# A change to a kernel

A Trainium2 kernel in Tile for eight cores. Each change is traced through the code before it is run; then its result is given, and at the end why.

## The inputs

From the reference program:

~~~python
kernel_name = 'mk_adaln_d1_jaxref_r4_a8c630'
_drawn_inputs = setup_float32
def setup_float32(seed: int=0):
    np.random.seed(seed)
    _w = jnp.asarray
    def _L0_attn_setup():
        import jax, jax.numpy as jnp
        import numpy as np
        B, S, DIM = (2, 512, 256)
        H, DH = (16, 64)
        WIN = 128
        key = jax.random.key(0)
        k1, k2, k3 = jax.random.split(key, 3)
        x = jax.random.normal(k1, (B, S, DIM), dtype=jnp.float32)
        Wqkv = jax.random.normal(k2, (DIM, 3 * H * DH), dtype=jnp.float32) * DIM ** (-0.5)
        Wout = jax.random.normal(k3, (H * DH, DIM), dtype=jnp.float32) * (H * DH) ** (-0.5)
        return {'x': x, 'Wqkv': Wqkv, 'Wout': Wout}
    _L0_attn_in = _L0_attn_setup()
    def _L0_ffn_setup():
        import math
        import jax, jax.numpy as jnp
        import numpy as np
        B, L, D, FF, E, K = (4, 512, 256, 1024, 8, 2)
        CAPACITY_FACTOR = 1.25
        T = B * L
        CAP = math.ceil(CAPACITY_FACTOR * T * K / E)
        key = jax.random.key(0)
        ks = jax.random.split(key, 7)
        return {'h': jax.random.normal(ks[0], (B, L, D), dtype=jnp.float32), 'gate_w': 0.02 * jax.random.normal(ks[1], (E, D), dtype=jnp.float32), 'gate_b': jnp.zeros((E,), dtype=jnp.float32), 'W1': 0.02 * jax.random.normal(ks[2], (E, D, FF), dtype=jnp.float32), 'b1': jnp.zeros((E, FF), dtype=jnp.float32), 'W2': 0.02 * jax.random.normal(ks[3], (E, FF, D), dtype=jnp.float32), 'b2': jnp.zeros((E, D), dtype=jnp.float32)}
    _L0_ffn_in = _L0_ffn_setup()
    _L0_c = _w((lambda *s: np.random.randn(*s).astype(np.float32) * 0.05)(2, 256))
    _L0_wmod = _w((lambda *s: np.random.randn(*s).astype(np.float32) * 0.05)(256, 6 * 256) * 256 ** (-0.5))
    _d = {'L0_attn_x': _L0_attn_in['x'], 'L0_attn_Wqkv': _L0_attn_in['Wqkv'], 'L0_attn_Wout': _L0_attn_in['Wout'], 'L0_ffn_gate_w': _L0_ffn_in['gate_w'], 'L0_ffn_gate_b': _L0_ffn_in['gate_b'], 'L0_ffn_W1': _L0_ffn_in['W1'], 'L0_ffn_b1': _L0_ffn_in['b1'], 'L0_ffn_W2': _L0_ffn_in['W2'], 'L0_ffn_b2': _L0_ffn_in['b2'], 'L0_c': _L0_c, 'L0_wmod': _L0_wmod}
    _x0 = _d['L0_attn_x']
    _d['L0_attn_x'] = jax.random.normal(jax.random.fold_in(jax.random.key(0), 1), (2, 2048, 256), dtype=_x0.dtype)
    del _x0
    return _d
def setup_float32(seed=0):
    import zlib
    import numpy as np
    out = dict(_drawn_inputs(seed))
    spreads = {'L0_ffn_gate_b': (0.0, 0.8), 'L0_ffn_b1': (0.0, 0.8), 'L0_ffn_b2': (0.0, 0.8)}
    factors = {'L0_ffn_gate_w': 5.811, 'L0_ffn_W1': 7.522, 'L0_ffn_W2': 6.024}
    for name, (base, spread) in spreads.items():
        noise = np.random.default_rng([zlib.crc32(name.encode()), seed]).standard_normal(out[name].shape)
        drawn = base * np.exp(spread * noise) if base else spread * noise
        out[name] = jnp.asarray(drawn.astype(out[name].dtype))
    for name, factor in factors.items():
        out[name] = (out[name] * factor).astype(out[name].dtype)
    return out
def setup_inputs():
    return {k: jnp.asarray(v).astype(jnp.bfloat16) for k, v in setup_float32(0).items()}
~~~

## The kernel

This version passes the check below. Parts that the changes do not touch are left out, as marked.

~~~python
import concourse.bass as bass
import concourse.tile as tile
from concourse import mybir
from concourse.replica_groups import get_cc_xor_peer_info
BF = mybir.dt.bfloat16
HF = mybir.dt.float16
F32 = mybir.dt.float32
U32 = mybir.dt.uint32
I32 = mybir.dt.int32
ACTF = mybir.ActivationFunctionType
ALU = mybir.AluOpType
AX = mybir.AxisListType
ENG = mybir.EngineType
CAP = 640.0
def input_shard_spec():
    return {
        "L0_attn_x": ("core_a", None, None),
        "L0_c": ("core_a", None),
    }
def kernel(tc, ins, outs):
    nc = tc.nc
    x = ins["L0_attn_x"]
# ... lines 23 to 29 left out
    with tc.sbuf_pool(name="const", bufs=1) as cp, tc.sbuf_pool(name="work", bufs=2) as wp, \
            tc.psum_pool(name="ps", bufs=1) as pp:
        bufs = {"s": 3, "a": 4, "acc": 1}
        def psum(tag, shape, dt, name):
            return pp.tile(shape, dt, name=name, tag=tag, bufs=bufs[tag])
        nc.scalar.preload_act_table_set("natural_log_exp_and_others")
        x_sb = cp.tile([128, 5, 256], BF, name="x_sb")
        hs = ((q_s * 4 + 15) % 16) * 128
        x_mine = lambda i: x[0, bass.ds(q_s * 512 + i * 256, 256), :].rearrange("(n p) d -> p n d", p=128)
        nc.sync.dma_start(out=x_sb[:, 1:3, :], in_=x_mine(0))
        nc.sync.dma_start(out=x_sb[:, 0, :], in_=x[0, bass.ds(hs, 128), :])
        nc.sync.dma_start(out=x_sb[:, 3:5, :], in_=x_mine(1))
        cT = cp.tile([128, 2], BF, name="cT")
        nc.scalar.dma_start(out=cT[:], in_=c[0, :].rearrange("(k p) -> p k", p=128))
        wmod_sb = cp.tile([128, 2, 1536], BF, name="wmod_sb")
        wmod_r = wmod[:, :].rearrange("(k p) e -> p k e", p=128)
        nc.scalar.dma_start(out=wmod_sb[:, :, 0:512], in_=wmod_r[:, :, 0:512])
        wqkv_sb = cp.tile([128, 2, 3072], BF, name="wqkv_sb")
        for j in (2, 1, 0):
            nc.sync.dma_start(out=wqkv_sb[:, :, j * 1024:(j + 1) * 1024],
                              in_=Wqkv[:, j * 1024:(j + 1) * 1024].rearrange("(k p) e -> p k e", p=128))
        nc.sync.dma_start(out=wmod_sb[:, :, 512:1536], in_=wmod_r[:, :, 512:1536])
        wout_sb = cp.tile([128, 8, 256], BF, name="wout_sb")
        nc.sync.dma_start(out=wout_sb[:], in_=Wout[:, :].rearrange("(k p) e -> p k e", p=128))
        gw8 = cp.tile([8, 256], BF, name="gw8")
        nc.sync.dma_start(out=gw8[:], in_=gate_w[:, :])
        gbias = cp.tile([128, 8], BF, name="gbias")
        nc.sync.dma_start(out=gbias[:], in_=gate_b[:].rearrange("(o e) -> o e", o=1).to_broadcast([128, 8]))
        b1n = cp.tile([128, 128], BF, name="b1n")
        nc.sync.dma_start(out=b1n[0:64, :], in_=b1[:, :].rearrange("e (f p) -> (e f) p", p=128))
        b2n = cp.tile([128, 256], BF, name="b2n")
        nc.vector.memset(b2n[:], 0.0)
        nc.sync.dma_start(out=b2n[0:8, :], in_=b2[:, :])
        w1_sb = cp.tile([128, 8, 2, 1024], BF, name="w1_sb")
        w2_sb = cp.tile([128, 8, 8, 256], BF, name="w2_sb")
        for e in range(8):
            nc.sync.dma_start(out=w1_sb[:, e], in_=W1[e].rearrange("(k p) f -> p k f", p=128))
            nc.sync.dma_start(out=w2_sb[:, e], in_=W2[e].rearrange("(k p) d -> p k d", p=128))
        order = tc.manual_schedule(engines={ENG.PE, ENG.DVE, ENG.Activation, ENG.Pool})
        order.__enter__()
        wz = cp.tile([128, 512], BF, name="wz")
        nc.vector.memset(wz[:], 0.0)
        wps_ = psum("s", [128, 512], F32, "warm")
        def warm(n):
            for i in range(n):
                nc.tensor.matmul(wps_[:], lhsT=wz[:, 0:128], rhs=wz[:], start=True, stop=True)
        warm(6)
        pid_v = nc.vector.partition_id()
        one_i = cp.tile([1, 2], I32, name="one_i")
        nc.vector.memset(one_i[:], 1)
        nc.vector.memset(one_i[:, 1:2], 256)
        ones_f = cp.tile([128, 128], F32, name="ones_f")
        nc.gpsimd.memset(ones_f[:], 1.0)
        ident = cp.tile([128, 128], F32, name="ident")
        nc.gpsimd.affine_select(out=ident[:], in_=ones_f[:], compare_op=ALU.is_equal, fill=0.0, base=0,
                                pattern=[[-1, 128]], channel_multiplier=1)
        ones_b = cp.tile([128, 128], BF, name="ones_b")
        nc.vector.memset(ones_b[:], 1.0)
        tri_b = cp.tile([128, 128], BF, name="tri_b")
        nc.gpsimd.affine_select(out=tri_b[:], in_=ones_b[:], compare_op=ALU.is_ge, fill=0.0, base=0,
                                pattern=[[1, 128]], channel_multiplier=-1)
        iota8 = cp.tile([128, 8], F32, name="iota8")
        nc.gpsimd.iota(iota8[:], pattern=[[1, 8]], base=0, channel_multiplier=0, allow_small_or_imprecise_dtypes=True)
        iotaS = cp.tile([128, 512], HF, name="iotaS")
        nc.gpsimd.iota(iotaS[:], pattern=[[1, 512]], base=1, channel_multiplier=0, allow_small_or_imprecise_dtypes=True)
        iota1 = cp.tile([128, 256], HF, name="iota1")
        nc.gpsimd.iota(iota1[:], pattern=[[1, 256]], base=1, channel_multiplier=0, allow_small_or_imprecise_dtypes=True)
        nc.gpsimd.memset(b1n[64:128, :], 0.0)
        ptab = cp.tile([128, 8], F32, name="ptab")
        nc.vector.memset(ptab[:], 1.0)
        nc.vector.memset(ptab[:, 0:1], 0.0)
        nc.vector.memset(ptab[:, 4:5], 0.0)
        flag = cp.tile([128, 1], F32, name="flag")
        nc.vector.tensor_copy(flag[:], ptab[:, bass.ds(pid_v, 1)])
        lt_i = cp.tile([128, 8, 8], F32, name="lt_i")
        nc.vector.memset(lt_i[:], 0.0)
        for j in range(1, 8):
            nc.vector.memset(lt_i[:, j, 0:j], 1.0)
        ltm = cp.tile([128, 8], F32, name="ltm")
        nc.vector.tensor_copy(ltm[:], lt_i[:].rearrange("p j r -> p (j r)")[:, bass.ds(pid_v * 8, 8)])
        fmask = cp.tile([128, 1], F32, name="fmask")
        nc.vector.tensor_scalar(out=fmask[:], in0=flag[:], scalar1=-1.0, scalar2=1e30, op0=ALU.add, op1=ALU.mult)
        one_c = cp.tile([128, 1], F32, name="one_c")
        nc.vector.memset(one_c[:], 1.0)
        zero8 = cp.tile([128, 8], F32, name="zero8")
        nc.vector.memset(zero8[:], 0.0)
        eps_t = cp.tile([128, 1], F32, name="eps_t")
        nc.vector.memset(eps_t[:], 1e-5)
        ident_h = cp.tile([128, 128], HF, name="ident_h")
        nc.vector.tensor_copy(ident_h[:], ident[:])
        ident_b = cp.tile([128, 128], BF, name="ident_b")
        nc.vector.tensor_copy(ident_b[:], ident[:])
        ce = cp.tile([128, 2], F32, name="ce")
        nc.scalar.activation(out=ce[:], in_=cT[:], func=ACTF.Exp, scale=-1.0)
        nc.vector.tensor_scalar(out=ce[:], in0=ce[:], scalar1=1.0, scalar2=None, op0=ALU.add)
        nc.vector.reciprocal(out=ce[:], in_=ce[:])
        sc = cp.tile([128, 2], F32, name="sc")
        nc.vector.tensor_tensor(out=sc[:], in0=cT[:], in1=ce[:], op=ALU.mult)
        scB = cp.tile([128, 2, 128], BF, name="scB")
        nc.vector.tensor_copy(scB[:], sc[:].unsqueeze(2).to_broadcast([128, 2, 128]))
        modT = cp.tile([128, 6, 2], F32, name="modT")
        def mod_cols(m0, m1):
            modp = psum(side[0], [128, 512], F32, "modp")
            for m in range(m0, m1):
                for k in range(2):
                    nc.tensor.matmul(modp[:, m:m + 1], lhsT=wmod_sb[:, k, m * 128:(m + 1) * 128], rhs=scB[:, k, 0:1],
                                     start=(k == 0), stop=(k == 1))
            yield
            nc.vector.tensor_copy(modT[:].rearrange("p a b -> p (a b)")[:, m0:m1], modp[:, m0:m1])
            yield
        sa, sb = modT[:, 0, :], modT[:, 3, :]
        ca1 = cp.tile([128, 2], F32, name="ca1")
        cb1 = cp.tile([128, 2], F32, name="cb1")
        side = ["a"]
        def mod_rows(gp, j, gi):
            for k in range(2):
                nc.tensor.matmul(gp[:, j * 256:(j + 1) * 256], lhsT=scB[:, k, :], rhs=wmod_sb[:, k, gi * 256:(gi + 1) * 256],
                                 start=(k == 0), stop=(k == 1))
        def gate(g, m):
            shape = list(m.shape)
            sg = wp.tile(shape, F32, name="sg%d" % shape[1], bufs=1)
            nc.vector.tensor_scalar(out=sg[:], in0=m, scalar1=0.0, scalar2=2.0, op0=ALU.is_ge, op1=ALU.mult)
            yield
            mag = wp.tile(shape, F32, name="mag%d" % shape[1], bufs=1)
            nc.vector.scalar_tensor_tensor(out=mag[:], in0=sg[:], scalar=-1.0, in1=m, op0=ALU.add, op1=ALU.mult)
            yield
            nc.vector.tensor_scalar(out=mag[:], in0=mag[:], scalar1=0.25, scalar2=None, op0=ALU.max)
            yield
            nc.vector.scalar_tensor_tensor(out=g, in0=sg[:], scalar=-1.0, in1=mag[:], op0=ALU.add, op1=ALU.mult)
            yield
        st1 = cp.tile([128, 5, 6], F32, name="st1")
        mv1 = cp.tile([128, 5, 2], F32, name="mv1")
        h_n = cp.tile([128, 5, 256], HF, name="h_n")
        hT = cp.tile([128, 2, 640], HF, name="hT")
        def stats1(blocks):
            for i in blocks:
                nc.vector.bn_stats(out=st1[:, i, :], in_=x_sb[:, i, :])
            for i in blocks:
                nc.vector.bn_aggr(out=mv1[:, i, :], in_=st1[:, i, :])
        rs1 = cp.tile([128, 5], F32, name="rs1")
        def rstd1(lo, hi):
            nc.scalar.activation(out=rs1[:, lo:hi], in_=mv1[:, lo:hi, 1], func=ACTF.Ln, bias=eps_t[:, 0:1])
            nc.scalar.activation(out=rs1[:, lo:hi], in_=rs1[:, lo:hi], func=ACTF.Exp, scale=-0.5)
        def norm1(i):
            nc.vector.tensor_scalar(out=h_n[:, i, :], in0=x_sb[:, i, :], scalar1=mv1[:, i, 0:1], scalar2=rs1[:, i:i + 1],
                                    op0=ALU.subtract, op1=ALU.mult)
        def scaled1(k, dst, src):
            if k == 0:
                nc.scalar.activation(out=dst, in_=src, func=ACTF.Identity, scale=ca1[:, k:k + 1], bias=sa[:, k:k + 1])
            else:
                nc.vector.tensor_scalar(out=dst, in0=src, scalar1=ca1[:, k:k + 1], scalar2=sa[:, k:k + 1], op0=ALU.mult, op1=ALU.add)
        def ln1(blocks):
            lo, hi = min(blocks), max(blocks) + 1
            stats1(blocks)
            yield
            rstd1(lo, hi)
            yield
            yield
            for i in blocks:
                norm1(i)
            yield
            i0, i1 = lo, hi
            for k in range(2):
                yield "psum"
                tp = psum(side[0], [128, 512], HF, "tp")
                for i in blocks:
                    nc.tensor.transpose(tp[:, (i - i0) * 128:(i - i0 + 1) * 128], h_n[:, i, k * 128:(k + 1) * 128], ident_h[:])
                dst, src = hT[:, k, i0 * 128:i1 * 128], tp[:, 0:(i1 - i0) * 128]
                yield
                scaled1(k, dst, src)
                yield
        def emit(g, n=1000):
            for _ in range(n):
                if next(g, "end") == "end":
                    return
        tps = {}
        def turned1(i):
            for k in range(2):
                tps[i, k] = psum("a", [128, 128], HF, "tp")
                nc.tensor.transpose(tps[i, k][:], h_n[:, i, k * 128:(k + 1) * 128], ident_h[:])
        def kept1(i):
            for k in range(2):
                scaled1(k, hT[:, k, i * 128:(i + 1) * 128], tps[i, k][:])
        stats1((1,))
        mc = mod_cols(0, 4)
        emit(mc, 1)
        rstd1(1, 2)
        emit(mc)
        nc.vector.tensor_scalar(out=ca1[:], in0=modT[:, 1, :], scalar1=1.0, scalar2=None, op0=ALU.add)
        stats1((2,))
        rstd1(2, 3)
        warm(3)
        norm1(1)
        turned1(1)
        nc.vector.bn_stats(out=st1[:, 0, :], in_=x_sb[:, 0, :])
        kept1(1)
        nc.vector.bn_aggr(out=mv1[:, 0, :], in_=st1[:, 0, :])
        rstd1(0, 1)
        warm(2)
        norm1(2)
        turned1(2)
        norm1(0)
        kept1(2)
        qT = cp.tile([128, 8, 512], HF, name="qT", tag="kq")
        kT = cp.tile([128, 8, 640], HF, name="kT", tag="kT")
        v_sb = cp.tile([128, 5, 16, 65], HF, name="v_sb")
        nc.gpsimd.memset(v_sb[:, :, :, 64:65], 1.0)
        nc.gpsimd.tensor_scalar(out=v_sb[:, 0, :, 64:65], in0=v_sb[:, 0, :, 64:65], scalar1=flag[:, 0:1], scalar2=None,
                                op0=ALU.mult)
        def v_half(j, hf):
            yield "psum"
            ps = psum(side[0], [128, 512], F32, "vps")
            for k in range(2):
                nc.tensor.matmul(ps[:], lhsT=hT[:, k, j * 128:(j + 1) * 128],
                                 rhs=wqkv_sb[:, k, 2048 + hf * 512:2048 + (hf + 1) * 512], start=(k == 0), stop=(k == 1))
            yield
            dst = v_sb[:, j, hf * 8:hf * 8 + 8, 0:64]
            src = ps[:].rearrange("p (h d) -> p h d", d=64)
            if j == 0 and hf == 0:
                nc.vector.tensor_scalar(out=dst, in0=src, scalar1=flag[:, 0:1], scalar2=None, op0=ALU.mult)
            elif j == 0:
                nc.scalar.activation(out=dst, in_=src, func=ACTF.Identity, scale=flag[:, 0:1])
            elif hf == 0:
                nc.vector.tensor_copy(dst, src)
            else:
                nc.scalar.copy(out=dst, in_=src)
            yield
        def qk_pair(hf, p):
            q0 = 256 * hf
            ps = psum("a", [128, 512], F32, "qps")
            for k in range(2):
                nc.tensor.matmul(ps[:, 0:256], lhsT=wqkv_sb[:, k, p * 128:(p + 1) * 128], rhs=hT[:, k, 128 + q0:384 + q0],
                                 start=(k == 0), stop=(k == 1))
            nc.scalar.copy(out=qT[:, p, q0:q0 + 256], in_=ps[:, 0:256])
            k0, k1 = (0, 384) if hf == 0 else (384, 640)
            ps = psum("a", [128, 512], F32, "kps")
            for k in range(2):
                nc.tensor.matmul(ps[:, 0:k1 - k0], lhsT=wqkv_sb[:, k, 1024 + p * 128:1024 + (p + 1) * 128], rhs=hT[:, k, k0:k1],
                                 start=(k == 0), stop=(k == 1))
            nc.vector.tensor_copy(kT[:, p, k0:k1], ps[:, 0:k1 - k0])
        rec_all = cp.tile([128, 2, 8, 2, 2], F32, name="rec_all")
        def attn_scores(hf, p):
            pss = [psum("s", [128, 512], F32, "sps%d" % h) for h in range(2)]
            for (j, i0, i1, s0) in ((0, 0, 1, 0), (1, 0, 2, 1), (2, 1, 2, 3)):
                for h in range(2):
                    r = slice(h * 64, h * 64 + 64)
                    nc.tensor.matmul(pss[h][:, s0 * 128:(s0 + i1 - i0) * 128],
                                     lhsT=kT[r, p, (2 * hf + j) * 128:(2 * hf + j + 1) * 128],
                                     rhs=qT[r, p, (2 * hf + i0) * 128:(2 * hf + i1) * 128], start=True, stop=True)
            pt = wp.tile([128, 2, 2, 2, 128], HF, name="pt", bufs=4)
            for h in range(2):
                nc.scalar.activation(out=pt[:, h].rearrange("p b c d -> p (b c d)"), in_=pss[h][:], func=ACTF.Exp, scale=0.125)
            for b in range(2):
                sgn = 1 if b == 0 else -1
                nc.gpsimd.affine_select(out=pt[:, :, :, b, :], in_=pt[:, :, :, b, :], compare_op=ALU.is_ge, fill=0.0,
                                        base=(-1 if b == 0 else 0), pattern=[[0, 2], [0, 2], [-sgn, 128]],
                                        channel_multiplier=sgn)
            return pt
        def attn_av(hf, p, pt):
# ... lines 289 to 296 left out
            o = wp.tile([128, 2, 128], HF, name="o", bufs=4)
# ... lines 298 to 300 left out
        def attn_tr(hf, p, o):
            tp = psum("a", [128, 256], HF, "otp")
            for i in range(2):
                nc.tensor.transpose(tp[:, i * 128:(i + 1) * 128], o[:, i, :], ident_h[:])
            oT = wp.tile([128, 256], HF, name="oT", bufs=4)
            nc.vector.tensor_copy(oT[:], tp[:])
            return oT
        def attn_proj(p, oT, acc):
            for i in range(2):
                nc.tensor.matmul(acc[:, i, :], lhsT=oT[:, i * 128:(i + 1) * 128], rhs=woutg[:, p, :],
                                 start=(p == 0 and i == 0), stop=(p == 7 and i == 1), skip_group_check=True)
        oks = {}
        def sums_in_range(hf):
            rec = rec_all[:, hf].rearrange("p a b c -> p (a b c)")
            cl = wp.tile([128, 32], F32, name="cl", bufs=1)
            nc.vector.tensor_scalar(out=cl[:], in0=rec, scalar1=1.0 / 32768.0, scalar2=64.0, op0=ALU.max, op1=ALU.min)
            yield
            eq = wp.tile([128, 32], F32, name="eq", bufs=1)
            nc.vector.tensor_tensor(out=eq[:], in0=cl[:], in1=rec, op=ALU.is_equal)
            yield "psum"
            ps = psum("a", [1, 32], F32, "okp")
            nc.tensor.matmul(ps[:], lhsT=one_c[:], rhs=eq[:], start=True, stop=True)
            yield
            ok = wp.tile([1, 1], I32, name="ok")
# ... lines 325 to 328 left out
        def attend_safe(hf, acc):
            bank, bank2 = [psum("s", [128, 512], F32, "bank%d" % i) for i in range(2)]
            ss = wp.tile([128, 512], F32, name="ss", tag="ohw", bufs=1)
            ptt = wp.tile([128, 512], HF, name="ptt", tag="ohw2", bufs=1)
            o = wp.tile([128, 2, 128], F32, name="so", tag="yb", bufs=1)
            col = wp.tile([128, 4], F32, name="col", bufs=1)
            mx, rc = col[:, 0:2], col[:, 2:4]
            nc.tensor.matmul(acc[:].rearrange("p a b -> p (a b)"), lhsT=wz[:, 0:128], rhs=wz[:], start=True, stop=True)
            qp = wp.tile([128, 256], HF, name="qp", bufs=1)
            kp = wp.tile([128, 384], HF, name="kp", bufs=1)
            vp = wp.tile([128, 3, 130], HF, name="vp", bufs=1)
            wo = wp.tile([128, 256], HF, name="wo", bufs=1)
            with tc.For_i(0, 8) as p:
# ... lines 342 to 345 left out
                for i in range(2):
                    kb = 2 * hf + i
                    for h in range(2):
                        r = slice(h * 64, h * 64 + 64)
                        nc.tensor.matmul((bank, bank2)[h][:, 0:256], lhsT=qp[r, i * 128:(i + 1) * 128],
                                         rhs=kp[r, i * 128:(i + 2) * 128], start=True, stop=True)
                    for h in range(2):
                        nc.vector.tensor_copy(ss[:, h * 256:h * 256 + 256], (bank, bank2)[h][:, 0:256])
                    s3 = ss[:].rearrange("p (h k) -> p h k", h=2)
                    if kb == 0:
                        nc.vector.tensor_scalar(out=s3[:, :, 0:128], in0=s3[:, :, 0:128], scalar1=fmask[:, 0:1], scalar2=None, op0=ALU.add)
                    for base, sgn in ((-1, 1), (128, -1)):
                        nc.gpsimd.affine_select(out=s3, in_=s3, compare_op=ALU.is_ge, fill=-1e30, base=base,
                                                pattern=[[0, 2], [sgn, 256]], channel_multiplier=-sgn)
                    nc.vector.tensor_reduce(out=mx, in_=s3, op=ALU.max, axis=AX.X)
                    nc.vector.tensor_scalar(out=mx, in0=mx, scalar1=-0.125, scalar2=None, op0=ALU.mult)
                    for h in range(2):
                        nc.scalar.activation(out=s3[:, h, :], in_=s3[:, h, :], func=ACTF.Exp, scale=0.125, bias=mx[:, h:h + 1])
# ... lines 364 to 377 left out
                for i in range(2):
                    nc.tensor.matmul(acc[:, i, :], lhsT=ptt[:, i * 128:(i + 1) * 128], rhs=wo[:],
                                     start=False, stop=True, skip_group_check=True)
        gwm = cp.tile([128, 2, 8], F32, name="gwm")
        cstB = cp.tile([128, 8], F32, name="cstB")
        sumB = cp.tile([128, 8], F32, name="sumB")
        b1f = cp.tile([128, 8, 8], F32, name="b1f")
        dgb = cp.tile([128, 2, 128], BF, name="dgb")
        cbR = cp.tile([128, 256], F32, name="cbR")
        sbR = cp.tile([128, 256], F32, name="sbR")
        woutg = cp.tile([128, 8, 256], HF, name="woutg")
        ga_b = cp.tile([128, 256], F32, name="ga_b")
        def prep_ga():
            yield "psum"
            yield from mod_cols(4, 12)
            nc.vector.tensor_scalar(out=cb1[:], in0=modT[:, 4, :], scalar1=1.0, scalar2=None, op0=ALU.add)
            yield "psum"
            gp = psum(side[0], [128, 512], F32, "gp")
            mod_rows(gp, 0, 2)
            mod_rows(gp, 1, 4)
            yield
            nc.vector.tensor_scalar(out=cbR[:], in0=gp[:, 256:512], scalar1=1.0, scalar2=None, op0=ALU.add)
            yield
            yield from gate(ga_b[:], gp[:, 0:256])
        def prep_sb():
            yield "psum"
            gp = psum(side[0], [128, 512], F32, "gp")
            mod_rows(gp, 0, 3)
            yield
            nc.vector.tensor_copy(sbR[:], gp[:, 0:256])
            yield
        def prep_gb():
            m = modT[:, 5, :]
            sg = wp.tile([128, 2], F32, name="gbs", bufs=1)
            gbc = wp.tile([128, 2], F32, name="gbc", bufs=1)
            nc.gpsimd.tensor_scalar(out=sg[:], in0=m, scalar1=0.0, scalar2=2.0, op0=ALU.is_ge, op1=ALU.mult)
            nc.gpsimd.tensor_scalar(out=sg[:], in0=sg[:], scalar1=-1.0, scalar2=None, op0=ALU.add)
            nc.gpsimd.tensor_tensor(out=gbc[:], in0=m, in1=sg[:], op=ALU.mult)
            nc.gpsimd.tensor_scalar(out=gbc[:], in0=gbc[:], scalar1=0.25, scalar2=None, op0=ALU.max)
            nc.gpsimd.tensor_tensor(out=gbc[:], in0=gbc[:], in1=sg[:], op=ALU.mult)
            for k in range(2):
                nc.gpsimd.tensor_scalar(out=dgb[:, k, :], in0=ident_b[:], scalar1=gbc[:, k:k + 1], scalar2=None, op0=ALU.mult)
        def prep_gate():
            gwTf = wp.tile([128, 2, 8], F32, name="gwTf", bufs=1)
            sbB = wp.tile([128, 2, 128], F32, name="sbB", bufs=1)
            nc.vector.tensor_copy(sbB[:], sb.unsqueeze(2).to_broadcast([128, 2, 128]))
            yield "psum"
            ps = psum(side[0], [128, 256], BF, "gwp")
            for k in range(2):
                nc.tensor.transpose(ps[:, k * 8:(k + 1) * 8], gw8[:, k * 128:(k + 1) * 128], ident_b[0:8, 0:8])
            nc.tensor.transpose(ps[:, 128:256], b1n[:], ident_b[:])
            yield
            nc.vector.tensor_copy(gwTf[:].rearrange("p a b -> p (a b)"), ps[:, 0:16])
            yield
            nc.vector.tensor_copy(b1f[:].rearrange("p a b -> p (a b)"), ps[:, 128:192])
            yield
            for k in range(2):
                nc.vector.tensor_scalar(out=gwm[:, k, :], in0=gwTf[:, k, :], scalar1=cb1[:, k:k + 1], scalar2=None, op0=ALU.mult)
            yield "psum"
            ps2 = psum(side[0], [128, 512], F32, "cstp")
            for k in range(2):
                nc.tensor.matmul(ps2[:, 0:8], lhsT=sbB[:, k, :], rhs=gwTf[:, k, :], start=(k == 0), stop=(k == 1))
            for k in range(2):
                nc.tensor.matmul(ps2[:, 8:16], lhsT=ones_f[:], rhs=gwm[:, k, :], start=(k == 0), stop=(k == 1))
            yield
            nc.vector.tensor_tensor(out=cstB[:], in0=ps2[:, 0:8], in1=gbias[:], op=ALU.add)
            nc.vector.tensor_copy(sumB[:], ps2[:, 8:16])
            yield
        x1 = cp.tile([128, 4, 256], F32, name="x1")
        mv2 = cp.tile([128, 4, 2], F32, name="mv2")
        rs2 = cp.tile([128, 4], F32, name="rs2")
        mb2 = cp.tile([128, 4], F32, name="mb2")
        h2b = cp.tile([128, 4, 256], BF, name="h2b")
        lg = cp.tile([128, 4, 8], F32, name="lg")
        def post(hf, acc):
            bl = slice(2 * hf, 2 * hf + 2)
            for i in range(2):
                nc.vector.tensor_tensor(out=x1[:, 2 * hf + i, :], in0=acc[:, i, :], in1=x_sb[:, 1 + 2 * hf + i, :], op=ALU.add)
                yield
            st = wp.tile([128, 2, 6], F32, name="st")
            for i in range(2):
                nc.vector.bn_stats(out=st[:, i, :], in_=x1[:, 2 * hf + i, :])
                yield
            for i in range(2):
                nc.vector.bn_aggr(out=mv2[:, 2 * hf + i, :], in_=st[:, i, :])
            yield "psum"
            tq = psum("a", [128, 512], F32, "tq")
# ... lines 465 to 469 left out
            x1T = wp.tile([128, 512], F32, name="x1T", bufs=1)
# ... lines 471 to 483 left out
            cs = wp.tile([128, 2, 8], F32, name="cs")
# ... lines 485 to 491 left out
        def modulate(i, how):
            hm_ = wp.tile([128, 256], F32, name="hmod", bufs=2)
# ... lines 494 to 508 left out
        m8 = cp.tile([128, 4, 8], F32, name="m8")
        ix = cp.tile([128, 4, 8], U32, name="ix")
        oh = cp.tile([128, 4, 3, 8], BF, name="oh")
        slot = cp.tile([128, 4, 2], F32, name="slot")
        prb = cp.tile([128, 4, 2], F32, name="prb")
        cca = cp.tile([128, 2, 3, 24], F32, name="cca")
        cc_ = [cca[:, h] for h in range(2)]
        inca = cp.tile([128, 2, 8], F32, name="inca")
        nb = [cp.tile([128, 2, 8], I32, name="nb%d" % h) for h in range(2)]
        done = set()
        def routing(hf):
            bl = slice(2 * hf, 2 * hf + 2)
            for i in range(2 * hf, 2 * hf + 2):
                nc.vector.max(out=m8[:, i, :], in_=lg[:, i, :])
            yield
            for i in range(2 * hf, 2 * hf + 2):
# ... lines 525 to 534 left out
            f = lambda i: oh[:, 2 * hf + i].rearrange("p c e -> p (c e)")
            nc.tensor.matmul(ps[:, 48:72], lhsT=ones_b[:], rhs=f(0), start=True, stop=False)
            nc.tensor.matmul(ps[:, 48:72], lhsT=ones_b[:], rhs=f(1), start=False, stop=True)
            nc.tensor.matmul(ps[:, 0:24], lhsT=tri_b[:], rhs=f(0), start=True, stop=True)
            nc.tensor.matmul(ps[:, 24:48], lhsT=ones_b[:], rhs=f(0), start=True, stop=False)
            nc.tensor.matmul(ps[:, 24:48], lhsT=tri_b[:], rhs=f(1), start=False, stop=True)
            yield
            cc = cc_[hf]
# ... lines 543 to 545 left out
            inc = inca[:, hf]
            nc.vector.tensor_scalar(out=nb[hf][:, 0, :], in0=n_e, scalar1=48.0, scalar2=None, op0=ALU.max)
            nc.vector.tensor_tensor_scan(out=inc, data0=n_e, data1=zero8[:], initial=0.0, op0=ALU.add, op1=ALU.add)
            yield
# ... lines 550 to 552 left out
        def places():
            nc.vector.tensor_tensor(out=inca[:], in0=inca[:], in1=cca[:, :, 2, 16:24], op=ALU.subtract)
            yield
            sl = wp.tile([128, 4, 8], F32, name="sl", bufs=1)
            nc.vector.tensor_tensor(out=sl[:].rearrange("p (h i) e -> p h i e", h=2), in0=cca[:, :, 0:2, 16:24],
                                    in1=inca[:].unsqueeze(2).to_broadcast([128, 2, 2, 8]), op=ALU.add)
            yield
            sl2 = wp.tile([128, 4, 2, 8], F32, name="sl2", bufs=1)
            nc.vector.tensor_tensor(out=sl2[:], in0=sl[:].unsqueeze(2).to_broadcast([128, 4, 2, 8]), in1=oh[:, :, 0:2, :], op=ALU.mult)
            yield
            nc.vector.tensor_reduce(out=slot[:], in_=sl2[:], op=ALU.add, axis=AX.X)
            yield
        def probs():
            ex = wp.tile([128, 4, 8], F32, name="ex", bufs=1)
# ... lines 567 to 571 left out
            se = wp.tile([128, 4, 1], F32, name="se", bufs=1)
# ... lines 573 to 578 left out
        ybT = [cp.tile([128, 2, 768], BF, name="ybT%d" % h) for h in range(2)]
        ytiles = []
        engs = {"pe": (nc.tensor, ENG.PE), "act": (nc.scalar, ENG.Activation), "dve": (nc.vector, ENG.DVE)}
        why = "constants, or counts and bases of 256 tokens"
        def y_psum(tag):
            y = psum(tag, [128, 2, 256], F32, "y_" + tag)
            nc.tensor.matmul(y[:].rearrange("p a b -> p (a b)"), lhsT=wz[:, 0:128], rhs=wz[:], start=True, stop=True)
            ytiles.append(y)
        chain = []
        waiting = []
        def fill(psum_ok=True):
            if waiting and not psum_ok:
                return
            waiting.clear()
            while chain:
                try:
                    if next(chain[0]):
                        waiting.append(1)
                    return
                except StopIteration:
                    chain.pop(0)
        late = {}
        jobs = [(h, e) for h in range(2) for e in range(8)]
        G = len(jobs)
        class Experts:
            def __init__(self, rates):
                self.rates = rates
                self.shp, self.ns, self.base, self.posr = {}, {}, {}, {}
                self.ohe, self.xg, self.hm = {}, {}, {}
            def load(self, hf):
                self.posr[hf] = wp.tile([128, 2, 8], F32, name="posr%d" % hf, bufs=1)
                oh2 = oh[:, 2 * hf:2 * hf + 2, 2, :]
                nc.vector.tensor_tensor(out=self.posr[hf][:], in0=cc_[hf][:, 0:2, 16:24], in1=oh2, op=ALU.mult)
                ld = lambda ap, et, lo, hi: nc.values_load_multi_w_load_instructions(
                    ap, engines=[et], min_val=lo, max_val=hi, skip_runtime_bounds_check_because=why)[1]
                self.ns[hf] = {key: ld(nb[hf][0:1, 0, :], engs[key][1], 1, 256) for key in ("dve", "pe", "act")}
                self.base[hf] = ld(nb[hf][0:1, 1, :], ENG.Activation, 0, 512)
                if hf == 1:
                    self.base7 = ld(nb[1][0:1, 1, 7:8], ENG.DVE, 0, 512)[0]
            def pick(self, g):
# ... lines 619 to 636 left out
                for i in range(2):
                    o = wp.tile([128, 256], BF, name="ohe%d" % i, bufs=3)
                    nc.vector.tensor_scalar(out=o[:].shape_from_register(sdve), in0=iota1[:].shape_from_register(sdve),
                                            scalar1=self.posr[hf][:, i, e:e + 1], scalar2=None, op0=ALU.is_equal)
                    self.ohe[g].append(o)
            def gather(self, g):
# ... lines 643 to 645 left out
                xg = wp.tile([128, 2, 256], BF, name="xg", bufs=3)
# ... lines 647 to 654 left out
            def rest(self, g, i):
                for _ in range(self.rates[jobs[g][0]][i]):
                    fill()
            def mm1(self, g, f0):
# ... lines 659 to 663 left out
                for f in (f0, f0 + 2):
                    on_act = f == f0
                    o = psum("s" if on_act else "a", [128, 2, 256], F32, "hps")
                    for j in range(2):
# ... lines 668 to 670 left out
                        if not on_act:
                            c0 = e * 8 + f + j
                            nc.tensor.matmul(o[:, j, :].shape_from_register(spe), lhsT=b1n[:],
                                             rhs=ident_b[:, c0:c0 + 1].to_broadcast([128, 256]).shape_from_register(self.shp["pe0", g]),
                                             start=False, stop=True)
                    m = wp.tile([128, 2, 256], BF, name="hm%d" % f, bufs=2)
                    if on_act:
# ... lines 678 to 680 left out
                    else:
                        nc.vector.tensor_scalar(out=m[:].shape_from_register(sdve2), in0=o[:].shape_from_register(sdve2),
                                                scalar1=0.0, scalar2=None, op0=ALU.max)
                    self.rest(g, 0 if on_act else 1)
                    hm += [m[:, 0, :], m[:, 1, :]]
            def y(self, g, k):
                return ytiles[g % 2][:, k, :]
            def bias2(self, g, k, y):
                e = jobs[g][1]
                nc.tensor.matmul(y.shape_from_register(self.shp["pe", g]), lhsT=b2n[:, k * 128:(k + 1) * 128],
                                 rhs=ident_b[:, e:e + 1].to_broadcast([128, 256]).shape_from_register(self.shp["pe0", g]),
                                 start=True, stop=False)
            def mm2(self, g, k):
                e = jobs[g][1]
                spe, hm, y = self.shp["pe", g], self.hm[g], self.y(g, k)
                self.bias2(g, k, y)
                for f in range(8):
                    nc.tensor.matmul(y.shape_from_register(spe), lhsT=w2_sb[:, e, f, k * 128:(k + 1) * 128],
                                     rhs=hm[f].shape_from_register(spe), start=False, stop=(f == 7))
                self.rest(g, 2)
            def store(self, g):
                hf, e = jobs[g]
                nc.scalar.copy(out=ybT[hf][:, :, bass.ds(self.base[hf][e], 256)], in_=ytiles[g % 2][:])
            def last(self):
                y1 = psum("s", [128, 512], F32, "ylast")
                ys = ytiles[1][:, 0, :], y1[:, 0:256]
                spe, hm = self.shp["pe", 15], self.hm[15]
                nc.tensor.matmul(y1[:], lhsT=wz[:, 0:128], rhs=wz[:], start=True, stop=True)
                for k in range(2):
                    self.bias2(15, k, ys[k])
# ... lines 711 to 715 left out
                    else:
                        nc.vector.tensor_copy(ybT[1][:, 1, bass.ds(self.base7, 256)], ys[1])
            def step(self, g, mid=lambda: None):
                if g + 2 < G:
                    self.pick(g + 2)
# ... lines 721 to 733 left out
        every = cp.tile([128, 8, 16], F32, name="every")
        cw = cp.tile([128, 4, 2], F32, name="cw")
        def exchange_counts():
            cnt2 = cp.tile([128, 16], F32, name="cnt2")
            nc.vector.tensor_tensor(out=cnt2[:], in0=cc_[0][:, 2, 0:16], in1=cc_[1][:, 2, 0:16], op=ALU.add)
            with tc.collective(replica_groups=[list(range(8))], shared_outs=[every[:]], sems=1) as cc:
                (recv,) = cc.sems
                inc = cc.remote_dma_broadcast_einops(every[:], cnt2[:], remote_sem=recv, repeat="R p f -> S p R f")
                cc.wait_inc(recv, inc, acquire=[every[:]])
            yield
        def keep_weights():
            base = cp.tile([128, 16], F32, name="base")
            ev2 = cp.tile([128, 16, 8], F32, name="ev2")
# ... lines 747 to 751 left out
            base1 = cp.tile([128, 16], F32, name="base1")
            nc.vector.tensor_tensor(out=base1[:], in0=base[:], in1=cc_[0][:, 2, 0:16], op=ALU.add)
            pos = cp.tile([128, 4, 16], F32, name="pos")
# ... lines 755 to 766 left out
        ohT = [cp.tile([128, 4, 256], BF, name="ohT%d" % h) for h in range(2)]
        def slots(hf):
            if hf == 0:
                late["ohs"] = cp.tile([128, 2, 2, 2, 512], BF, name="ohs", tag="kT")
            ohs_ = late["ohs"]
            for i in range(2):
                for ch in range(2):
                    nc.gpsimd.tensor_scalar(out=ohs_[:, hf, i, ch, :], in0=iotaS[:], scalar1=slot[:, 2 * hf + i, ch:ch + 1], scalar2=None,
                                            op0=ALU.is_equal)
            yield
        def diagonals(hf):
            if hf == 0:
                late["diag"] = wp.tile([128, 4, 2, 128], BF, name="diag", tag="ohw", bufs=1)
            diag = late["diag"]
            for i in range(2):
                for ch in range(2):
                    b = 2 * hf + i
                    nc.vector.tensor_scalar(out=diag[:, b, ch, :], in0=ident_b[:], scalar1=cw[:, b, ch:ch + 1], scalar2=None, op0=ALU.mult)
                yield
        def weights(hf):
# ... lines 787 to 797 left out
                    nc.vector.tensor_copy(ohT[hf][:, 0:2, :], wps[:])
                else:
                    nc.scalar.copy(out=ohT[hf][:, 2:4, :], in_=wps[:])
                yield
        combined = set()
        res = [cp.tile([128, 2, 256], BF, name="res%d" % h) for h in range(2)]
        combined = set()
        def combine(hf):
            yb = wp.tile([128, 4, 256], BF, name="yb", bufs=1)
            yts = [psum("a", [128, 2, 256], F32, "ytp") for _ in range(2)] if hf == 1 else [None, None]
            def turn(j, ks):
                if yts[j] is None:
                    yts[j] = psum("a", [128, 2, 256], F32, "ytp")
                for k in ks:
                    for s in range(2):
                        q = 2 * j + s
                        nc.tensor.matmul(yts[j][:, s, k * 128:(k + 1) * 128], lhsT=ybT[hf][:, k, q * 128:(q + 1) * 128], rhs=dgb[:, k, :],
                                         start=True, stop=True)
            def keep(j):
                if j == 0:
                    nc.vector.tensor_copy(yb[:, 0:2, :], yts[0][:])
                else:
                    nc.scalar.copy(out=yb[:, 2:4, :], in_=yts[1][:])
            def outcome(i):
                ps = psum("a", [128, 256], F32, "fps")
                for s in range(4):
                    nc.tensor.matmul(ps[:], lhsT=ohT[hf][:, s, i * 128:(i + 1) * 128], rhs=yb[:, s, :], start=(s == 0), stop=(s == 3))
                return ps
            def add(i, ps):
                nc.vector.tensor_tensor(out=res[hf][:, i, :], in0=ps[:], in1=x1[:, 2 * hf + i, :], op=ALU.add)
            if hf == 1:
                for k in range(2):
                    for j in range(2):
                        turn(j, (k,))
                warm(2)
                keep(0)
                keep(1)
                for i in range(2):
                    add(i, outcome(i))
                return
            for j in range(2):
                turn(j, (0, 1))
                yield
                keep(j)
                yield
            yield
            for i in range(2):
                ps = outcome(i)
                yield
                yield
                add(i, ps)
                if i == 1:
                    combined.add(hf)
                yield
        of = out[:, :, :].rearrange("b s d -> (b s) d").rearrange("(r i p) d -> p r i d", r=8, p=128)
        fins = {}
        def blank(hf):
            fin = fins[hf] = cp.tile([128, 2, 8, 256], BF, name="fin%d" % hf, tag="wqkv_sb" if hf == 0 else "kq")
            for i in range(2):
                nc.gpsimd.memset(fin[:, i, 1:8], 0.0)
        def send(cc, hf):
            fin = fins[hf]
            sems = cc.sems[2 * hf:2 * hf + 2]
            for arm in tc.SwitchCoreId([ENG.Pool]):
                r = arm.logical % 8
                peer = lambda a, b: get_cc_xor_peer_info(arm.logical - r + a, a ^ b, node_id_4=arm.node_id_4)
                if r == 0 and hf == 0:
                    cc.wait_entry_barrier(synchronizes=[fins[h][:, i, 1:8] for h in range(2) for i in range(2)])
                for i in range(2):
# ... lines 867 to 875 left out
            for i in range(2):
                nc.sync.dma_start(out=of[:, 1:8, 2 * hf + i, :], in_=fin[:, i, 1:8])
        emit(v_half(1, 0))
        emit(v_half(1, 1))
        turned1(0)
        kept1(0)
        for j in (2, 0):
            for h in range(2):
                emit(v_half(j, h))
        consts = {key: nc.values_load_multi_w_load_instructions(one_i[0:1, :], engines=[et], min_val=1, max_val=256,
                                                                skip_runtime_bounds_check_because=why)[1]
# ... lines 887 to 889 left out
        N = len(seq)
        def at(t, n, mid=lambda: None, first=lambda: None):
            ns = [n] * 4 if isinstance(n, int) else list(n)
            def rest(psum_ok=False):
                for _ in range(ns.pop(0)):
                    fill(psum_ok or t >= 9 or side[0] == "acc")
            def project(u):
                hf, p = seq[u]
                if p == 0:
                    accs[hf] = psum("acc", [128, 2, 256], F32, "acc")
                attn_proj(p, oTs.pop(u), accs[hf])
            if t + 1 < N:
                qk_pair(*seq[t + 1])
                if t == 11:
                    while chain:
                        fill()
                    project(7)
                    with tc.If(oks[0] < 128, preferred_fallthrough_block=True):
                        attend_safe(0, accs[0])
                    chain.extend([post(0, accs[0]), routing(0)])
                first()
                rest(True)
            if t - 2 in pts:
                os_[t - 2] = attn_av(*seq[t - 2], pts.pop(t - 2))
                rest()
            if t < N:
                pts[t] = attn_scores(*seq[t])
                rest()
            mid()
            if t - 3 in os_:
                oTs[t - 3] = attn_tr(*seq[t - 3], os_.pop(t - 3))
            if t - 4 in oTs:
                project(t - 4)
            rest(True)
        ex = Experts(((1, 2, 0), (1, 1, 0)))
        qk_pair(0, 0)
        side[0] = "acc"
        chain.extend([prep_ga(), ln1((3, 4)), v_half(3, 0), v_half(3, 1), v_half(4, 0), v_half(4, 1), prep_gate(), prep_sb()])
        for t in range(9):
            if t == 4:
                side[0] = "a"
            at(t, 1 if t < 6 else 2)
            if 2 <= t:
                nc.gpsimd.tensor_tensor(out=woutg[:, t - 2, :], in0=wout_sb[:, t - 2, :], in1=ga_b[:], op=ALU.mult)
        nc.gpsimd.tensor_tensor(out=woutg[:, 7, :], in0=wout_sb[:, 7, :], in1=ga_b[:], op=ALU.mult)
        while chain:
            fill()
        prep_gb()
        chain.append(sums_in_range(0))
        at(9, (0, 0, 0, 1))
        at(10, (1, 1, 1, 0))
        at(11, (2, 0, 1, 3))
        m0, m1 = modulate(0, "act"), modulate(1, "dve")
        at(12, (1, 1, 0, 2))
        emit(m1, 1)
        at(13, (2, 1, 1, 1), first=lambda: emit(m0, 2))
        emit(m0)
        at(14, (0, 0, 1, 3))
        def start():
            emit(m1)
            ex.load(0)
            ex.pick(0)
            ex.pick(1)
        at(15, (0, 0, 0), start)
        assert 0 in done
        while chain:
            fill()
        ex.gather(0)
        y_psum("a")
        at(16, 0)
        blank(0)
        ex.pick(2)
# ... lines 962 to 969 left out
        def guard():
            at(19, 0)
            emit(g1)
            with tc.If(oks[1] < 128, preferred_fallthrough_block=True):
                attend_safe(1, accs[1])
            blank(1)
            chain.extend([post(1, accs[1]), routing(1), modulate(2, "pool"), modulate(3, "act"), exchange_counts(), places(), probs(),
                          slots(0), slots(1)])
            fill()
            fill()
# ... lines 980 to 986 left out
        for g in range(6, 9):
            ex.step(g)
        chain.extend([keep_weights(), diagonals(0), weights(0), combine(0), diagonals(1), weights(1)])
        ex.step(9)
        ex.step(10)
        with tc.collective(replica_groups=[list(range(8))], shared_outs=[fins[h][:, i, 1:8] for h in range(2) for i in range(2)],
# ... lines 993 to 999 left out
            ex.store(14)
            while chain:
                fill()
            ex.last()
            emit(combine(1))
            send(cc, 1)
        order.__exit__(None, None, None)
~~~

## The check

Each version is built for the chip and then run in the instruction-level simulator with its race detector on. The run must end, and the outputs must be finite and agree with the reference within bounds. A version can fail by a data race, a semaphore race, a deadlock, NaN or inf, wrong values, a read of memory that it has not written, or a refusal by the build. The simulator fills memory that was never written with NaN and refuses most reads of bytes that still belong to an earlier tile. Tile gives a tile its slot at its first write; tiles of one tag take their slots in the order in which the code first writes them, while other ready work may be reordered; a deadlock over slots is found when the kernel is built.

## Change 1, to the kernel above

~~~diff
--- before.py
+++ after.py
@@ -70,9 +70,10 @@
         wz = cp.tile([128, 512], BF, name="wz")
         nc.vector.memset(wz[:], 0.0)
         wps_ = psum("s", [128, 512], F32, "warm")
-        def warm(n):
+        def warm(n, ps=None):
+            ps = ps or wps_
             for i in range(n):
-                nc.tensor.matmul(wps_[:], lhsT=wz[:, 0:128], rhs=wz[:], start=True, stop=True)
+                nc.tensor.matmul(ps[:], lhsT=wz[:, 0:128], rhs=wz[:], start=True, stop=True)
         warm(6)
         pid_v = nc.vector.partition_id()
         one_i = cp.tile([1, 2], I32, name="one_i")
@@ -148,14 +149,12 @@
         def gate(g, m):
             shape = list(m.shape)
             sg = wp.tile(shape, F32, name="sg%d" % shape[1], bufs=1)
-            nc.vector.tensor_scalar(out=sg[:], in0=m, scalar1=0.0, scalar2=2.0, op0=ALU.is_ge, op1=ALU.mult)
+            nc.vector.tensor_scalar(out=sg[:], in0=m, scalar1=0.0, scalar2=-0.5, op0=ALU.is_ge, op1=ALU.add)
             yield
             mag = wp.tile(shape, F32, name="mag%d" % shape[1], bufs=1)
-            nc.vector.scalar_tensor_tensor(out=mag[:], in0=sg[:], scalar=-1.0, in1=m, op0=ALU.add, op1=ALU.mult)
-            yield
-            nc.vector.tensor_scalar(out=mag[:], in0=mag[:], scalar1=0.25, scalar2=None, op0=ALU.max)
-            yield
-            nc.vector.scalar_tensor_tensor(out=g, in0=sg[:], scalar=-1.0, in1=mag[:], op0=ALU.add, op1=ALU.mult)
+            nc.vector.scalar_tensor_tensor(out=mag[:], in0=m, scalar=4.0, in1=sg[:], op0=ALU.mult, op1=ALU.mult)
+            yield
+            nc.vector.scalar_tensor_tensor(out=g, in0=mag[:], scalar=0.5, in1=sg[:], op0=ALU.max, op1=ALU.mult)
             yield
         st1 = cp.tile([128, 5, 6], F32, name="st1")
         mv1 = cp.tile([128, 5, 2], F32, name="mv1")
@@ -178,11 +177,17 @@
                 nc.scalar.activation(out=dst, in_=src, func=ACTF.Identity, scale=ca1[:, k:k + 1], bias=sa[:, k:k + 1])
             else:
                 nc.vector.tensor_scalar(out=dst, in0=src, scalar1=ca1[:, k:k + 1], scalar2=sa[:, k:k + 1], op0=ALU.mult, op1=ALU.add)
+        def stats34():
+            for i in (3, 4):
+                nc.vector.bn_stats(out=st1[:, i, :], in_=x_sb[:, i, :])
+                yield
+            for i in (3, 4):
+                nc.vector.bn_aggr(out=mv1[:, i, :], in_=st1[:, i, :])
+            yield
         def ln1(blocks):
             lo, hi = min(blocks), max(blocks) + 1
-            stats1(blocks)
-            yield
             rstd1(lo, hi)
+            yield
             yield
             yield
             for i in blocks:
@@ -829,7 +834,7 @@
                 for k in range(2):
                     for j in range(2):
                         turn(j, (k,))
-                warm(2)
+                warm(2, psum("s", [128, 512], F32, "warm2"))
                 keep(0)
                 keep(1)
                 for i in range(2):
@@ -924,7 +929,7 @@
         ex = Experts(((1, 2, 0), (1, 1, 0)))
         qk_pair(0, 0)
         side[0] = "acc"
-        chain.extend([prep_ga(), ln1((3, 4)), v_half(3, 0), v_half(3, 1), v_half(4, 0), v_half(4, 1), prep_gate(), prep_sb()])
+        chain.extend([prep_ga(), stats34(), ln1((3, 4)), v_half(3, 0), v_half(3, 1), v_half(4, 0), v_half(4, 1), prep_gate(), prep_sb()])
         for t in range(9):
             if t == 4:
                 side[0] = "a"
~~~

### Trace

1. Hunks in order.
 (a) `warm` gains `ps=None` and `ps = ps or wps_`; PSUM tag "s", 3 bufs.
 (b) `gate`: three Vector instructions instead of four; tiles `sg256` and `mag256`, PSUM tile `gp`, output `ga_b`.
 (c) New generator `stats34`: `st1`, `mv1`, `x_sb` blocks 3 and 4. `ln1` loses `stats1(blocks)` and one yield, and gains one yield after `rstd1`.
 (d) In `combine(1)`, `warm(2)` writes a new "s" tile, `warm2`, instead of `wps_`.
 (e) `stats34()` goes into the chain between `prep_ga()` and `ln1((3, 4))`.

2. Arithmetic of `gate`. The old code had sg = 2 or 0, sg-1 = s = ±1, mag = max(s·m, 0.25), g = s·mag. The new sg = [m>=0] - 0.5 = s/2. The new mag = (m·4)·(s/2) = 2|m|. The new g = max(2|m|, 0.5)·(s/2) = s·max(|m|, 0.25). For m = 0.1 both give 0.25; for m = -0.6 both give -0.6; for m = 0 both give +0.25. All factors are powers of two, so rounding does not move. The values are equal.

3. Operands of `gate`. `m` is `gp[:, 0:256]` in PSUM. The second instruction takes `in0=m` from PSUM and `in1=sg[:]` from SBUF, one PSUM tensor input; the Trainium skill's PSUM page warns only when both tensor inputs come from PSUM. The third takes `mag` and `sg`, both SBUF from partition 0, so no quadrant mismatch. `sg` is written by the first instruction before either read, and `mag` by the second. The shape [128, 256] F32 is unchanged.

4. Does `ga_b` still exist, in code order, before `woutg`? The first Pool read is `nc.gpsimd.tensor_tensor(out=woutg[:, t - 2, :], ... in1=ga_b[:])` after `at(2)`. With n = 1, `at(0)` calls `rest` three times (after qk, after scores, at the end), as does `at(1)`; `at(2)` calls it four times because 0 is in `pts`. That is 10 fills, all allowed since `side[0] == "acc"`.
 `prep_ga` by fill: 1 "psum", 2 modp matmuls, 3 copy, 4 `cb1` and "psum", 5 `mod_rows`, 6 `cbR`, 7 sg, 8 mag, 9 g. Previously g fell on fill 10, the last in time. It now comes one earlier, so `ga_b` is written before the read.

5. New chain after that. Fill 10: `gate` and `prep_ga` end, the pop follows, and `stats34` runs `bn_stats` for block 3. Fill 11: block 4. Fill 12: both `bn_aggr`. Fill 13: `stats34` ends and `ln1` runs `rstd1(3, 5)`. Fill 14: bare yield. `at(3)` has four rests, so 14 fills are done when it ends.
 Writers come before readers: `st1[:, 3:5]` at 10 and 11 before 12, and `mv1[:, 3:5]` at 12 before the Ln at 13. `x_sb[:, 3:5]` comes from the third load, whose wait Tile derives from the tile access. `rs1[:, 3:5]` is written at 13, before the norms.

6. Is `hT` of blocks 3 and 4 complete before its first use? Assuming the order of `seq` (its line is left out) that `project(7)` at t == 11 indicates, `qk_pair(1, 0)` is called at the start of `at(7)` and reads `hT[:, k, 384:640]`. From t = 4, `side[0]` is "a", and up to t = 8 a fill while `waiting` makes progress only in the first and last rests.
 t = 4: first rest, the last bare yield; second, both `norm1`; third, "psum", waiting; last, the k=0 transposes.
 t = 5: first, `scaled1` k=0; second, "psum"; third, blocked; last, the k=1 transposes.
 t = 6, two fills per rest: the first fill is `scaled1` k=1, and the second ends `ln1` and starts `v_half(3, 0)`.
 So `hT` is full early in `at(6)`, before `at(7)`.

7. Does this differ from before? Formerly fills 11 to 14 were stats, rstd, bare, norms, and `at(4)` opened with "psum"; its two middle rests were blocked, and its last rest did the k=0 transposes. The new chain reaches that same point in the same rest: the two extra steps fill the formerly blocked rests. Everything later in the chain, the `v_half` jobs and `prep_gate` included, keeps its place.

8. Could the "acc" slot, one buffer, be caught? `accs[0]` is first written by `project(0)` in `at(4)`. Side tiles in "acc" are `modp`, last read at fill 3, and `gp`, last read by the new mag at fill 8 (both PSUM reads of `m` are in the first two instructions). The `tp` tiles of `ln1` are allocated after t == 4 set `side[0] = "a"`, so no later reader holds the "acc" slot across `project(0)`.

9. Life of `wps_`. A tile's release depends on all its accessors, so the old late `warm(2)` kept one "s" bank until the end, leaving two. Now its last access is the early `warm(2)` before `norm1(2)`, and three banks rotate. `attn_scores` takes two, `attend_safe` two, `hps` one at a time, `ylast` one. None asks for more than before, and more are free.
 Could a recycled bank give stale data? The scores write columns 0:128, 128:384 and 384:512 with `start=True` before the Exp reads all 512; `ylast` is zeroed in full by a `start=True` matmul. Release dependencies order the reuse of banks between engines.

10. Can `warm2` deadlock at the end? Its first write on TensorE follows the four `turn` calls. Earlier "s" tiles are `hps` tiles and `ylast`, whose readers are in `mm1` and `last` (partly left out); the visible reader `nc.vector.tensor_copy(ybT[1][:, 1, bass.ds(self.base7, 256)], ys[1])` stands before `emit(combine(1))`, and `turn` needs `ybT` anyway. No such reader waits for `warm2`; `keep(0)` comes after it and reads the "a" tiles. The wait is met. Even if the second `ytiles` tile (allocation left out) is in "s", its use ends in `last`.

11. `warm2` details. Shape [128, 512] F32 is one bank; `lhsT` and `rhs` are `wz`, written at the start. It is never read, so it only needs a released slot. `ps or wps_` takes the passed tile if the object is truthy; were it falsy, the write would go to `wps_`. A tile's truth value is not defined in the printed lines, which leaves a small residual risk.

12. Weighing. The values of `gate` are identical, each statistic is written before its read, and the chain rejoins the old schedule at t = 4. The riskiest new access is the write of `warm2` into a recycled "s" bank, closed by the `ys[1]` copy that precedes `emit(combine(1))`. Partly left out are `last`, `mm1`, `attend_safe` and the line of `seq`; no fault follows from what is printed. The forecast is a pass.

Verdict before the run: it passes the check (chance of passing: 90 in 100).

### Result

The version passed the check.

## Why change 1 passed

A near version read memory that it had not written, or went out of bounds:

~~~text
concourse.bass_interp.WorkerFailure: Worker process crashed during simulation: 1 (exit code 1), 2 (exit code 1), 3 (exit code 1), 4 (exit code 1), 5 (exit code 1), 6 (exit code 1), 7 (exit code 1), 8 (exit code 1)
Worker 1 raised RuntimeError: Attempt to read data for sbuf tensor ga_b_281 (id: 59) accessed memory that's uninitialized
(The other workers' errors are in this exception's `raised`, and on stderr.)
~~~

From that version to this one:

~~~diff
--- before.py
+++ after.py
@@ -930,5 +930,5 @@
         qk_pair(0, 0)
         side[0] = "acc"
-        chain.extend([stats34(), prep_ga(), ln1((3, 4)), v_half(3, 0), v_half(3, 1), v_half(4, 0), v_half(4, 1), prep_gate(), prep_sb()])
+        chain.extend([prep_ga(), stats34(), ln1((3, 4)), v_half(3, 0), v_half(3, 1), v_half(4, 0), v_half(4, 1), prep_gate(), prep_sb()])
         for t in range(9):
             if t == 4:
~~~

The deciding place is the first Pool read of `ga_b`, in `woutg[:, t - 2, :]` right after `at(2)`. Nothing ties that read to the chain's progress except a count of fills: `at(0)`, `at(1)` and `at(2)` run 3, 3 and 4, so 10.

With `prep_ga()` first, the write of `ga_b` is issued on fill 9 (1 "psum", 2 modp, 3 copy, 4 `cb1`, 5 `mod_rows`, 6 `cbR`, 7 `sg`, 8 `mag`, 9 `g`). The read follows it in code order, so Tile can order the two. The four-instruction gate of the earlier kernel would have written it on fill 10, also in time.

The near version has `stats34()` first. Fills 1 to 3 go to the statistics; fill 4 ends that generator and yields `prep_ga`'s "psum". Then `sg` falls on 10, `mag` on 11 and the write of `ga_b` on 12, inside `at(3)`. The Pool read stands earlier in the code than any write, and the message names exactly that tensor: `ga_b_281` "accessed memory that's uninitialized". The deciding rule comes from the code and the message: a read issued before the writing line gets unwritten bytes.

On a chip. No chip run of this version is shown, and a pass in the simulator leaves that open.

The trace in hindsight. Step 4 decided it: the 10 fills and the write of `ga_b` on fill 9 recount correctly, as do steps 5 to 7. Step 6 rested on the left-out line of `seq`; step 9's "`hps` one at a time" and step 10's closing of the `hps` and `ylast` readers rested on the partly printed `mm1` and `last`. The pass settles, for the simulator, the doubt in step 11 about `ps or wps_`, in that nothing failed there: either `warm2` found a slot or the write went to `wps_`, and the pass alone does not show which. Step 12 ranked `warm2` as the riskiest access, whereas the near version's run shows that the margin of one fill at `ga_b` was the tighter one.

To carry over. When a generator is added to or moved within a fill-driven chain, count the fills up to each reader that stands outside the chain, and check that the write it needs is issued before that line.
